# A change to a kernel

A Trainium2 kernel in raw Bass. Each change is traced through the code before it is run; then its result is given, and at the end why.

## The inputs

The reference program's inputs, by name, type and shape:

~~~text
x: float32 [16, 64, 256]
ctx_2048: float32 [16, 64, 256]
mask_1xSxS2_ff0: float32 [1, 64, 64]
g_xattn: float32 [4]
g_ffn: float32 [4]
L0_xattn_Wq: float32 [256, 2048]
L0_xattn_bq: float32 [2048]
L0_xattn_Wk: float32 [256, 512]
L0_xattn_bk: float32 [512]
L0_xattn_Wv: float32 [256, 512]
L0_xattn_bv: float32 [512]
L0_xattn_Wo: float32 [2048, 256]
L0_xattn_qn_w: float32 [128]
L0_xattn_kn_w: float32 [128]
L0_ffn_gate_weight: float32 [32, 256]
L0_ffn_gate_up_proj: float32 [32, 192, 256]
L0_ffn_down_proj: float32 [32, 256, 96]
L0_ffn_similarity: float32 [32, 32]
L1_xattn_Wh: float32 [2, 128, 128]
L1_xattn_wg_w: float32 [256, 256]
L1_xattn_wo_w: float32 [256, 256]
L1_xattn_gn_gamma: float32 [256]
L1_xattn_gn_beta: float32 [256]
L1_ffn_gate_w: float32 [704, 256]
L1_ffn_up_w: float32 [704, 256]
L1_ffn_down_w: float32 [256, 704]
L1_ffn_gate_s: float32 [704]
L1_ffn_up_s: float32 [704]
L1_ffn_down_s: float32 [256]
L2_xattn_Wq: float32 [256, 256]
L2_xattn_bq: float32 [256]
L2_xattn_Wkv: float32 [256, 512]
L2_xattn_bkv: float32 [512]
L2_xattn_Wp: float32 [256, 256]
L2_xattn_bp: float32 [256]
L2_ffn_gate_w: float32 [16, 256]
L2_ffn_w_gate: float32 [16, 256, 176]
L2_ffn_w_up: float32 [16, 256, 176]
L2_ffn_w_down: float32 [16, 176, 256]
L2_ffn_sw_gate: float32 [256, 352]
L2_ffn_sw_up: float32 [256, 352]
L2_ffn_sw_down: float32 [352, 256]
L3_xattn_ln_w: float32 [256]
L3_xattn_ln_b: float32 [256]
L3_xattn_wq: float32 [2048, 256]
L3_xattn_wq_scale: float32 []
L3_xattn_q_in_scale: float32 [256]
L3_xattn_wqx: float32 [2048, 256]
L3_xattn_wqx_scale: float32 []
L3_xattn_qx_in_scale: float32 [256]
L3_xattn_wk: float32 [1024, 256]
L3_xattn_wk_scale: float32 []
L3_xattn_k_in_scale: float32 [256]
L3_xattn_wv: float32 [1024, 256]
L3_xattn_wv_scale: float32 []
L3_xattn_v_in_scale: float32 [256]
L3_xattn_w_kv_x: float32 [2048, 256]
L3_xattn_qln_w: float32 [128]
L3_xattn_qln_b: float32 [128]
L3_xattn_kln_w: float32 [128]
L3_xattn_kln_b: float32 [128]
L3_xattn_qxln_w: float32 [128]
L3_xattn_qxln_b: float32 [128]
L3_xattn_kxln_w: float32 [128]
L3_xattn_kxln_b: float32 [128]
L3_xattn_wproj: float32 [256, 4096]
L3_xattn_proj_w_scale: float32 []
L3_xattn_proj_in_scale: float32 []
L3_xattn_proj_smooth: float32 [4096]
L3_ffn_router_w: float32 [8, 256]
L3_ffn_gate_up_proj: float32 [8, 256, 1024]
L3_ffn_down_proj: float32 [8, 512, 256]
L3_ffn_shared_gate_w: float32 [256, 512]
L3_ffn_shared_up_w: float32 [256, 512]
L3_ffn_shared_down_w: float32 [512, 256]
~~~

## The kernel

This version passes the check below. Parts that the changes do not touch are left out, as marked.

~~~python
from contextlib import ExitStack, contextmanager
import numpy as np
import concourse.bass as bass
from concourse import mybir
F32 = mybir.dt.float32
BF16 = mybir.dt.bfloat16
F32R = mybir.dt.float32r
U16 = mybir.dt.uint16
U32 = mybir.dt.uint32
ALU = mybir.AluOpType
ACT = mybir.ActivationFunctionType
X, XY = mybir.AxisListType.X, mybir.AxisListType.XY
P = 128
BATCH, SEQ, HID = 16, 64, 256
TOK = BATCH * SEQ
NT = TOK // P
KC = HID // P
HD = 128
NH = 16
HALF = TOK // 2
# ... lines 21 to 24 left out
    def __init__(self, eng, sem, base=0):
        self.eng, self.sem, self.base, self.n, self.per = eng, sem, base, 0, 0
    def add(self, ins):
        self.n += 1
        ins.then_inc(self.sem, 1)
    def join(self):
        self.eng.wait_ge(self.sem, self.base + self.n)
    def after(self, ins):
        self.add(ins)
        self.join()
class Core:
# ... lines 36 to 38 left out
        self.psum = ctx.enter_context(nc.psum_tensor("psum", [P, 8, 512], F32))
# ... lines 40 to 44 left out
        self.identb = self.sb(ctx, "identb", [P, P], BF16)
# ... lines 46 to 54 left out
    def sb(self, ctx, name, shape, dt=F32):
        self.count += 1
        return ctx.enter_context(self.nc.sbuf_tensor(f"{name}_{self.count}", shape, dt))
    def sem(self, ctx, name):
        self.count += 1
        s = self.stage.enter_context(self.nc.semaphore(f"{name}_{self.count}"))
        self.used.append(s)
        return s
# ... lines 63 to 69 left out
                def _(pool):
                    nums = [s.num for s in self.used]
                    pool.sem_clear(range(min(nums), max(nums) + 1))
# ... lines 73 to 79 left out
        def _(sp):
            sp.dma_start(c.norm[:], d["ctx_2048"].rearrange("(t p) d -> p t d", p=P)).then_inc(c.ctx_in, 16)
            sp.dma_start(c.resid[:], d["x"].rearrange("(t p) d -> p t d", p=P)).then_inc(c.x_in, 16)
        @block.scalar
        def _(act):
            act.dma_start(c.gate_raw[:, 0:4], d["g_xattn"].partition_broadcast(P)).then_inc(c.gates_in, 16)
            act.dma_start(c.gate_raw[:, 4:8], d["g_ffn"].partition_broadcast(P)).then_inc(c.gates_in, 16)
# ... lines 87 to 93 left out
            def _(sp):
                sp.wait_ge(c.x_in, 16)
            @block.scalar
            def _(act):
                act.wait_ge(c.gates_in, 32)
                nc.scalar.activation(c.gate[:], c.gate_raw[:], ACT.Tanh).then_inc(gates_ready, 1)
                act.wait_ge(c.ctx_in, 16)
            @block.vector
            def _(dve):
                nc.vector.memset(c.mhalf[:], -0.5).then_inc(consts, 1)
            @block.gpsimd
            def _(pool):
                nc.gpsimd.memset(c.ident[:], 0.0).then_inc(ident_set, 1)
                pool.wait_ge(ident_set, 1)
                nc.gpsimd.affine_select(out=c.ident[:], in_=c.ident[:], compare_op=ALU.not_equal, fill=1.0, base=0,
                                        pattern=[[-1, P]], channel_multiplier=1).then_inc(ident_set, 1)
                pool.wait_ge(ident_set, 2)
                nc.gpsimd.tensor_copy(c.identb[:], c.ident[:]).then_inc(ident_ready, 1)
# ... lines 112 to 115 left out
        stored = c.sem(st, "stored")
        with nc.Block() as block:
            @block.sync
            def _(sp):
                sp.dma_start(out.rearrange("(t p) d -> p t d", p=P), c.resid[:]).then_inc(stored, 16)
                sp.wait_ge(stored, 16)
# ... lines 122 to 137 left out
        transposed, stored = c.sem(st, "transposed"), c.sem(st, "stored")
        with nc.Block() as block:
            @block.tensor
            def _(pe):
                pe_transpose_tokens(c, pe, src, None, transposed)
            @block.scalar
            def _(act):
                act_store_transposed(c, act, dst, transposed, stored)
def layernorm(c, src, dst, dstT, eps=1e-5, clear=None):
    nc, halves = c.nc, (range(0, NT // 2), range(NT // 2, NT))
    with ExitStack() as st:
        chain_s, pool_s, var_ready, rstd_ready, shift_ready, norm_ready, transposed, stored, ln_cleared = (
            c.sem(st, n) for n in ("ln_chain", "ln_pool", "var_ready", "rstd_ready", "shift_ready", "norm_ready",
                                   "transposed", "stored", "ln_cleared"))
        late_ready = c.sem(st, "late_ready")
# ... lines 153 to 186 left out
            def _(act):
                act.wait_ge(shift_ready, 1)
                for t in halves[0]:
                    nc.scalar.activation(dst[:, t, :], src[:, t, :], ACT.Identity, scale=c.rstd[:, t:t + 1],
                                         bias=c.shift[:, t:t + 1]).then_inc(norm_ready, 1)
                if dstT is not None:
                    act_store_transposed(c, act, dstT, transposed, stored)
            if dstT is not None:
                @block.tensor
                def _(pe):
                    pe_transpose_tokens(c, pe, dst, (norm_ready, late_ready), transposed)
# ... lines 198 to 206 left out
            def _(sp):
                for b in range(2):
                    sp.dma_start(self.wgu[:, b], gu[b]).then_inc(self.gu_in[b], 16)
                    sp.dma_start(self.wd[:, b], dn[b]).then_inc(self.dn_in[b], 16)
# ... lines 211 to 222 left out
            def _(sp):
                sp.sem_inc(dn_ready, 4)
                with sp.Fori(1, chunks // unroll) as i:
                    for u in range(unroll):
                        j, b = unroll * i + u, u % 2
                        sp.wait_ge(dn_ready, 2 * j + 2)
                        sp.dma_start(wgu[:, b], gu[bass.ds(j, 1)].rearrange("o p k f -> p (o k) f")
                                     ).then_inc(gu_in[b], 16)
                        sp.dma_start(wd[:, b], dn[bass.ds(j, 1)].rearrange("o p k -> p (o k)")
                                     ).then_inc(dn_in[b], 16)
# ... lines 233 to 305 left out
            def _(dve):
                if col_scale is not None:
                    nc.vector.tensor_tensor(acc[:], acc[:], col_scale[:].unsqueeze(1).to_broadcast([P, NT, HID]),
                                            ALU.mult).then_inc(scaled_s, 1)
                    dve.wait_ge(scaled_s, 1)
                nc.vector.scalar_tensor_tensor(out=c.resid[:], in0=acc[:], scalar=c.gate[:, gate:gate + 1],
                                               in1=c.resid[:], op0=ALU.mult, op1=ALU.add).then_inc(added, 1)
def softmax_rows(c, dve, chain, logits, p, small, exp_go, exp_done, n, turn=1):
# ... lines 314 to 340 left out
    nc, d, E, K, S = c.nc, c.dram, 32, 8, 4
# ... lines 342 to 364 left out
        add = c.sb(st, "add", [P, NT, S])
        with nc.Block() as block:
            @block.sync
            def _(sp):
                sp.wait_ge(bd_ready, 1)
                for j in range(S):
                    sp.dma_start(simbd[j * E:(j + 1) * E, j * E:(j + 1) * E],
                                 d["L0_ffn_similarity"]).then_inc(sim_in, 16)
            @block.gpsimd
            def _(pool):
                nc.gpsimd.iota(iota[:], pattern=[[1, E]], base=0, channel_multiplier=0,
                               allow_small_or_imprecise_dtypes=True).then_inc(consts, 1)
# ... lines 377 to 391 left out
            def _(act):
                act.wait_ge(exp_go, 1)
                nc.scalar.activation(p[:], p[:], ACT.Exp).then_inc(exp_done, 1)
                act.wait_ge(oh_turned, 1)
                for h in range(2):
                    nc.scalar.activation(secT[:, 4 * h:4 * h + 4, :],
                                         c.psum[:, 1 + h, :].rearrange("p (t n) -> p t n", t=4),
                                         ACT.Copy).then_inc(oh_stored, 1)
# ... lines 400 to 444 left out
    last = c.nc.tensor.matmul(out, before[:], mask[:], start=True, stop=False)
    for s in range(NT - 1):
        last = c.nc.tensor.matmul(out[:, s + 1:NT, :], ones[:], mask[:, s:s + 1, :].to_broadcast([P, NT - 1 - s, n]),
                                  start=False, stop=s == NT - 2)
    return last
def router2(c, weight, put, get, widx):
    nc, d, E, K, CAP = c.nc, c.dram, 16, 4, 128
    with ExitStack() as st:
        consts, chain_s, logits_ready, exp_go, exp_done, mask_ready, rank_ready = (c.sem(st, n) for n in (
            "consts", "chain", "logits_ready", "exp_go", "exp_done", "mask_ready", "rank_ready"))
# ... lines 455 to 457 left out
        before = c.sb(st, "before", [P, P], BF16)
# ... lines 459 to 487 left out
            def _(pe):
                pe_logits(c, pe, wr, 0, E).then_inc(logits_ready, 1)
                pe.wait_ge(consts, 7)
                pe.wait_ge(mask_ready, 1)
                slots_before(c, pe, 1, before, ones, mask, E).then_inc(rank_ready, 1)
            @block.scalar
            def _(act):
                act.wait_ge(exp_go, 1)
                nc.scalar.activation(p[:], p[:], ACT.Exp).then_inc(exp_done, 1)
# ... lines 497 to 529 left out
        consts, chain_s, logits_ready, top_ready, exp_done, scaled, rank_ready, mask_ready = (c.sem(st, n) for n in (
            "consts", "chain", "logits_ready", "top_ready", "exp_done", "scaled", "rank_ready", "mask_ready"))
# ... lines 532 to 540 left out
        before = c.sb(st, "before", [P, P], BF16)
# ... lines 542 to 561 left out
            def _(pe):
                pe_logits(c, pe, wr, 7, E).then_inc(logits_ready, 1)
                pe.wait_ge(consts, 6)
                pe.wait_ge(mask_ready, 1)
                slots_before(c, pe, 1, before, ones, mask, E)
                for t in range(NT):
                    last = nc.tensor.matmul(c.psum[:, 2, 0:E], ones[:], mask[:, t, :], start=t == 0, stop=t == NT - 1)
                last.then_inc(rank_ready, 1)
            @block.scalar
            def _(act):
                act.wait_ge(top_ready, 1)
                nc.scalar.activation(sig[:, 0, :], top[:, :, 0], ACT.Exp, scale=-1.0).then_inc(exp_done, 1)
# ... lines 574 to 614 left out
        turned, stored, comb_out, h_read, silu_done, products, h_done, outputs, added = (c.sem(st, n) for n in (
            "turned", "stored", "comb_out", "h_read", "silu_done", "products", "h_done", "outputs", "added"))
# ... lines 617 to 626 left out
            def _(pe):
                for t in range(NT):
                    last = nc.tensor.transpose(c.psum[0:experts, t // 4, t % 4 * P:(t % 4 + 1) * P], comb[:, t, :],
                                               c.ident[:])
                last.then_inc(turned, 1)
            @block.scalar
            def _(act):
                act.wait_ge(turned, 1)
                nc.scalar.activation(combT[:], c.psum[0:experts, 0:2, :].rearrange("p b n -> p (b n)"), ACT.Copy
                                     ).then_inc(stored, 1)
            @block.sync
            def _(sp):
                sp.wait_ge(stored, 1)
                sp.dma_start(d["L0_comb"], combT[:]).then_inc(comb_out, 16)
# ... lines 641 to 656 left out
                run_tiles(sp, [("L", u, 0) for u in range(group)], {"L": fetch}, count=steps)
# ... lines 658 to 682 left out
            def _(act):
                def silu(i, v):
                    act.wait_ge(products, units * i + v + 1)
                    nc.scalar.activation(sg[:, v % 2], c.psum[:, v % 2 * 2, :], ACT.Silu).then_inc(silu_done, 1)
                run_tiles(act, [("S", v, 0) for v in range(units)], {"S": silu}, count=steps)
# ... lines 688 to 700 left out
                run_tiles(dve, [("H", v, 0) for v in range(units)], {"H": hidden}, count=steps)
# ... lines 702 to 723 left out
    rows = tiles * P
# ... lines 725 to 754 left out
                def _(pe):
                    for n, (lo, hi) in enumerate(groups):
                        for k in range(KC):
                            for t in range(lo, hi):
                                last = nc.tensor.transpose(c.psum[:, 2 * n + k, (t - lo) * P:(t - lo + 1) * P],
                                                           xg[:, t, k * P:(k + 1) * P], c.ident[:])
                            last.then_inc(turned, 1)
                @block.scalar
                def _(act):
                    for n, (lo, hi) in enumerate(groups):
                        act.wait_ge(turned, 2 * n + 1)
                        nc.scalar.activation(xgT[:, 0, lo * P:hi * P], c.psum[:, 2 * n, 0:(hi - lo) * P],
                                             ACT.Copy).then_inc(stored, 1)
                @block.vector
                def _(dve):
                    for n, (lo, hi) in enumerate(groups):
                        dve.wait_ge(turned, 2 * n + 2)
                        nc.vector.tensor_copy(xgT[:, 1, lo * P:hi * P], c.psum[:, 2 * n + 1, 0:(hi - lo) * P]
                                              ).then_inc(stored, 1)
# ... lines 774 to 784 left out
                def _(pool):
                    for m in range(unroll, tiles):
                        pool.wait_ge(outputs, m - unroll + 1)
                        fetch(m)
# ... lines 789 to 812 left out
                def _(act):
                    def silu(i, u):
                        m = unroll * i + u
                        act.wait_ge(products, m + 1)
                        nc.scalar.activation(sg[:, u].rearrange("p n t -> p (n t)"), gates(u), ACT.Silu
                                             ).then_inc(silu_done, 1)
                    run_tiles(act, [("S", u, 0) for u in range(unroll)], {"S": silu}, count=tiles // unroll)
# ... lines 820 to 830 left out
                    run_tiles(dve, delayed("H", "Y", unroll), {"H": hidden, "Y": store}, count=tiles // unroll)
                @block.sync
                def _(sp):
                    def send(i, u):
                        m = unroll * i + u
                        sp.wait_ge(y_stored, m + 1)
                        sp.dma_start(ys[bass.ds(m, 1)].rearrange("o p d -> p (o d)"), xg[:, m, :]
                                     ).then_inc(y_out, 16)
                    run_tiles(sp, [("O", u, 0) for u in range(unroll)], {"O": send}, count=tiles // unroll)
                    sp.wait_ge(y_out, 16 * tiles)
        with ExitStack() as inner:
            back = c.sb(inner, "back", [P, NT, choices, HID])
            chain_s = c.sem(st, "chain")
# ... lines 844 to 846 left out
                def _(pool):
                    for t in range(NT):
                        for k in range(choices):
                            nc.gpsimd.indirect_dma_start(
                                back[:, t, k, :], None, ys.rearrange("t p d -> (t p) d"),
                                bass.IndirectOffsetOnAxis(ap=get[:, t, k:k + 1], axis=0)).then_inc(gathered[t], 16)
# ... lines 853 to 871 left out
        def _(pool):
            nc.gpsimd.memset(zeros[:], 0.0).then_inc(cleared, 1)
        @block.sync
        def _(sp):
            sp.wait_ge(cleared, 1)
            sp.dma_start(c.dram[name + "_slots"][0:tiles * P].rearrange("(t p) d -> p t d", p=P),
                         zeros[:].unsqueeze(1).to_broadcast([P, tiles, HID])).then_inc(slots_zeroed, 16)
# ... lines 879 to 885 left out
    d, K, tiles = c.dram, 4, 16
# ... lines 887 to 932 left out
def run_tiles(eng, steps, do, chain=None, before=None, count=NT, peel_last=False):
# ... lines 934 to 951 left out
        chain.base, chain.n = first + (count - 1) * per, 0
# ... lines 953 to 956 left out
def heads_attention(c, steps, sources, blocks, units, kv_heads, eps, w_out, out_scale, mask=None, quant=None):
# ... lines 958 to 962 left out
    NQ = 4 if NN % 4 == 0 else NN
    per_kv = NH // G
    scale = HD ** -0.5
# ... lines 966 to 1127 left out
                    v.tensor_tensor(dst, ps[:, j % 2, :], b["bias"], ALU.add).then_inc(evacuated, 1)
# ... lines 1129 to 1237 left out
def load(c, st, waits, name, shape, src=None):
# ... lines 1239 to 1247 left out
            def _(sp):
                for buf, src in waits[0::2]:
                    sp.dma_start(buf[:], src).then_inc(self.sp_in, 16)
            @block.scalar
            def _(act):
                for buf, src in waits[1::2]:
                    act.dma_start(buf[:], src).then_inc(self.act_in, 16)
# ... lines 1255 to 1257 left out
            def _(sp):
                sp.wait_ge(self.sp_in, 16 * len(self.waits[0::2]))
            @block.scalar
            def _(act):
                act.wait_ge(self.act_in, 16 * len(self.waits[1::2]))
# ... lines 1263 to 1266 left out
def attn0(c, before):
    with ExitStack() as st:
# ... lines 1269 to 1273 left out
        bias = c.sb(st, "bias", [P, 6, 512])
# ... lines 1275 to 1287 left out
        qT = c.sb(st, "qT", [P, 2, NH, SEQ])
        kT = c.sb(st, "kT", [P, 4, P])
# ... lines 1290 to 1292 left out
        blocks += [dict(src="x", w=wq[:, :, 512 * b:512 * b + 512], normed=True, bias=bias[:, b],
                        dst=by_head(qT, b), wT=norms[:, 0:1], bT=None) for b in range(4)]
# ... lines 1295 to 1298 left out
class Attn3Weights:
# ... lines 1300 to 1313 left out
    def source(self, c, n):
        x, part = self.pieces[n]
        u = self.UNITS[x]
        half, d = u % 2, c.dram
        if part[0] == "q":
            at = 1024 * half + 512 * int(part[1])
            return d["L3_wqx" if u >= 2 else "L3_wq"][:, :, at:at + 512]
        if part[0] == "p":
            at = 8 * u + 4 * int(part[1])
            return d["L3_wproj"][:, at:at + 4, :]
        return d["L3_w" + part][:, :, 512 * half:512 * half + 512]
    def target(self, n, low):
        x, part = self.pieces[n]
        s = x % 2
        if part[0] == "q":
            at = 512 * int(part[1])
            return self.wq[:, s, low, :, at:at + 512]
        if part[0] == "p":
            at = 4 * int(part[1])
# ... lines 1333 to 1338 left out
    def load_kv(self, c, sp, x):
        half = self.UNITS[x] % 2
        for n in range(2):
            at = 1024 * n + 512 * half
# ... lines 1343 to 1346 left out
            def _(sp):
                for n in range(2):
                    self.load(c, sp, n)
                self.load_kv(c, sp, 0)
def attn3(c, before):
    nc, d = c.nc, c.dram
    ps = c.psum
    scale, eps = HD ** -0.5, 1e-5
    with ExitStack() as st:
# ... lines 1356 to 1384 left out
        qT = c.sb(st, "qT", [P, 2, 8, SEQ])
        kT = c.sb(st, "kT", [P, 4, P])
# ... lines 1387 to 1426 left out
        with nc.Block() as block:
            @block.sync
            def _(sp):
                for n in range(2, len(pieces)):
                    if n == number[2, "q0"]:
                        sp.wait_ge(proj_ready, 32)
                        weights.load_kv(c, sp, 2)
                    sp.wait_ge(lo_done, n - 1)
                    weights.load(c, sp, n)
            @block.tensor
            def _(pe):
                def free_ring(use):
                    at = place[use]
# ... lines 1440 to 1498 left out
                def values(n):
# ... lines 1500 to 1502 left out
                    for pair in range(4):
                        for r in range(2):
                            rows = slice(64 * r, 64 * r + 64)
# ... lines 1506 to 1538 left out
            def _(act):
                def evacuate(n, j):
                    act.wait_ge(proj_ready, 4 * n + j + 1)
                    if j < 3:
                        wait(act, turned, 3 * (n - 2) + 3)
                        dst = qs[:, slot(n, (1, 2, 0)[j]), :]
                    else:
                        wait(act, o_ready, n - 2)
                        dst = v[:, n % 3, :]
                    nc.scalar.activation(dst, ps[:, place["P", n, j] % 2, :], ACT.Copy).then_inc(evacuated, 1)
                def store(n, j):
# ... lines 1550 to 1552 left out
                    wait(act, s_ready, n)
                    dst = (kT[:].rearrange("p h (r n) -> p h r n", r=2) if j == 0 else
                           qT[:, :, 4 * j - 4:4 * j, :].rearrange("p r h n -> p h r n"))
                    nc.scalar.activation(dst, ps[:, 2 + m % 2, :].rearrange("p (h r n) -> p h r n", h=4, r=2), ACT.Identity,
                                         scale=norms[:, row, 0:1], bias=norms[:, row, 1:2]).then_inc(stored, 1)
                def exps(n):
                    act.wait_ge(exp_go, n + 1)
                    nc.scalar.activation(probs[:], probs[:], ACT.Exp, scale=scale).then_inc(exp_done, 1)
                def store_probs(n):
                    act.wait_ge(pt_turned, n + 1)
                    wait(act, o_ready, n)
                    nc.scalar.activation(probsT[:].rearrange("p h n -> p (h n)"), ps[:, 5, :], ACT.Copy
                                         ).then_inc(pt_stored, 1)
                def scale_out(n):
                    act.wait_ge(o_ready, n + 1)
                    wait(act, a_ready, n - 1)
                    for h in range(8):
                        col = 8 * units[n // 8] + h
                        last = nc.scalar.activation(y[n % 2][:, h * P:(h + 1) * P].rearrange("p (r n) -> p r n", r=2),
                                                    ps[:, 6:8, h * SEQ:(h + 1) * SEQ], ACT.Copy,
                                                    scale=smooth_inv[:, col:col + 1])
# ... lines 1574 to 1594 left out
                def scale_x(s, half):
                    cols = slice(HALF * half, HALF * half + HALF)
                    act.wait_ge(x_ready, taken_before[s, half])
                    for k in range(KC):
                        nc.scalar.activation(xb[:, 512 * k:512 * k + 512], c.xT[:, k, cols], ACT.Copy,
                                             scale=in_inv[:, s, k:k + 1]).then_inc(x_scaled, 1)
# ... lines 1601 to 1603 left out
                for k in range(KC):
                    nc.scalar.activation(c.xT[:, k, HALF:], c.xT[:, k, HALF:], ACT.Identity, scale=ln[:, 0, k:k + 1],
                                         bias=ln[:, 1, k:k + 1]).then_inc(affine, 1)
# ... lines 1607 to 1629 left out
            def _(pool):
                g, chain = nc.gpsimd, Chain(pool, pool_s)
                def low_part(n):
                    pool.wait_ge(hi_done, n + 1)
                    g.tensor_tensor(weights.target(n, 1), weights.staged(n), weights.target(n, 0).bitcast(F32),
                                    ALU.subtract).then_inc(lo_done, 1)
# ... lines 1636 to 1652 left out
            def _(dve):
                g, chain = nc.vector, Chain(dve, chain_s)
                def round_fp8(out, at, magnitude, ready):
# ... lines 1656 to 1658 left out
                    g.tensor_tensor(out, at, magnitude, ALU.subtract).then_inc(ready, 1)
                def take(s, half):
                    taken = taken_before.get((s, half), 0)
                    cols = slice(HALF * half, HALF * half + HALF)
# ... lines 1663 to 1674 left out
                    at, magnitude = (a.rearrange("p (k n) -> p k n", k=KC) for a in (xb, big))
# ... lines 1676 to 1693 left out
                def less_max(n):
                    dve.wait_ge(s_ready, n + 1)
# ... lines 1696 to 1698 left out
                    g.tensor_tensor(probs[:].rearrange("p (g k) -> p g k", k=64), s, bc(mx[:, 0, :], [P, 8, 64]),
                                    ALU.subtract).then_inc(exp_go, 1)
                def normalise_probs(n):
                    dve.wait_ge(exp_done, n + 1)
# ... lines 1703 to 1706 left out
                def quantise(n):
# ... lines 1708 to 1711 left out
                    at = y[n % 2]
                    chain.after(g.tensor_scalar(at, at, -448.0, 448.0, ALU.max, ALU.min))
                    round_fp8(attnT[:].rearrange("p h n -> p (h n)"), at, big, a_ready)
                def add_out(n):
                    dve.wait_ge(f_ready, n + 1)
                    at = c.resid[:, n % 8, :]
                    g.scalar_tensor_tensor(out=at, in0=ps[:, place["F", n, 0] % 2, 0:HID], scalar=out_scale[:, 0:1], in1=at,
                                           op0=ALU.mult, op1=ALU.add).then_inc(added, 1)
# ... lines 1720 to 1751 left out
def decay_by_key():
    gam = (1.0 - 2.0 ** (-5.0 - np.arange(2, dtype=np.float32))).astype(np.float32)
    at = np.arange(SEQ, dtype=np.float32)
# ... lines 1755 to 1759 left out
def attn1(c, before):
    nc = c.nc
    with ExitStack() as st:
# ... lines 1763 to 1776 left out
        qT = c.sb(st, "qT", [P, 2, TOK])
        kT = c.sb(st, "kT", [P, 2, TOK])
# ... lines 1779 to 1781 left out
        (qk_ready, qk_stored, v_ready, v_stored, s_ready, mix_zero, chain_s, mix_ready, o_ready, o_stored) = (
            c.sem(st, n) for n in ("qk_ready", "qk_stored", "v_ready", "v_stored", "s_ready", "mix_zero", "chain",
                                   "mix_ready", "o_ready", "o_stored"))
        out = c.norm
        with nc.Block() as block:
            @block.tensor
            def _(pe):
# ... lines 1789 to 1804 left out
                for h in range(2):
                    for r in range(2):
# ... lines 1807 to 1810 left out
                        last.then_inc(s_ready, 1)
                pe.wait_ge(mix_ready, 4)
                for t in range(NT):
# ... lines 1814 to 1816 left out
                    if t % 2:
                        last.then_inc(o_ready, 1)
            @block.scalar
            def _(act):
# ... lines 1821 to 1832 left out
                for g in range(4):
                    act.wait_ge(o_ready, g + 1)
# ... lines 1835 to 1837 left out
            def _(dve):
                chain = Chain(dve, chain_s)
                chain.after(nc.vector.memset(mix[:], 0.0))
                for h in range(2):
                    for r in range(2):
                        dve.wait_ge(s_ready, 2 * h + r + 1)
                        rows = slice(64 * r, 64 * r + 64)
# ... lines 1845 to 1854 left out
        (chain2, y_ready, turned, stored, p_ready, added) = (
            c.sem(st, n) for n in ("chain2", "y_ready", "turned", "y_stored", "p_ready", "added"))
        with nc.Block() as block:
# ... lines 1858 to 1871 left out
            def _(pe):
                pe_transpose_tokens(c, pe, normed, (y_ready,), turned)
                for t in range(NT):
                    if t % 2 == 0:
                        pe.wait_ge(stored, t // 2 + 1)
# ... lines 1877 to 1882 left out
            def _(act):
                act_store_transposed(c, act, yT, turned, stored)
LAG2, RING2 = 6, 8
def order2():
    pe, at = [], {"6": "W'", "9": "Y0'", "10": "Y1'"}
# ... lines 1888 to 1894 stand in the diff
        "dve": order(" ".join("M" + h + " " + extra.get(h, "") for h in heads)),
        "pool": order(" ".join("N" + h for h in heads)),
        "sp": order(" ".join("D" + h for h in heads)),
    }
ORDER2 = order2()
def run_flat(steps, do):
    for i in range(NT + 1):
        for what, n, of_last in steps:
            if i >= of_last and i - of_last < NT:
                do[what](i - of_last, n)
def attn2(c, before):
    nc = c.nc
    H, D = NH, 16
    LN255 = float(np.log(255.0))
    with ExitStack() as st:
# ... lines 1910 to 1913 left out
        bias = c.sb(st, "bias", [P, 2, HID])
        w += [(c.router[:, :, 0:16], c.dram["L2_router"]), (c.router[:, :, 16:24], c.dram["L3_router"])]
        w.append((bias[:, 0], c.dram["L2_xattn_bq"].partition_broadcast(P)))
        w.append((bias[:, 1], c.dram["L2_bk"].partition_broadcast(P)))
        bv = load(c, st, w, "L2_bv", [P, KC])
        bp = c.sb(st, "bp", [P, HID])
        w.append((bp, c.dram["L2_xattn_bp"].partition_broadcast(P)))
        loads = Loads(c, w)
        if before is not None:
# ... lines 1923 to 1932 stand in the diff
            parts = c.sb(inner, "parts", [P, 2, NT, H, 4, D], BF16)
            inv = c.sb(inner, "inv", [P, NT, 2, H])
            vT = c.sb(inner, "vT", [P, KC, TOK])
            vb = c.sb(inner, "vb", [P, KC, TOK], BF16)
            (chain_s, pool_s, qk_ready, qk_read, v_ready, vT_ready, vb_ready, parts_ready, turned, stored, v_turned,
             v_stored, query_parts, zeros_set) = (c.sem(inner, n) for n in (
                 "chain", "pool_chain", "qk_ready", "qk_read", "v_ready", "vT_ready", "vb_ready", "parts_ready",
                 "turned", "stored", "v_turned", "v_stored", "query_parts", "zeros_set"))
            with nc.Block() as block:
                @block.tensor
                def _(pe):
# ... lines 1944 to 1950 left out
                    for n, (m, half) in enumerate((m, f) for m in range(KC) for f in range(2)):
                        pe.wait_ge(qk_read, n + 1)
                        for k in range(KC):
                            last = nc.tensor.matmul(c.psum[:, n, :], wkv[:, k, HID + m * P:HID + (m + 1) * P],
                                                    c.ctxT[:, k, half * HALF:(half + 1) * HALF], start=k == 0,
                                                    stop=k == KC - 1)
                        last.then_inc(v_ready, 1)
                    for n in range(2 * NT):
# ... lines 1959 to 1961 left out
                            pe.wait_ge(query_parts, 3)
                            pe.wait_ge(zeros_set, 2)
                        b = 6 + n % 2
# ... lines 1965 to 1974 stand in the diff
                    for t in range(NT):
                        for m in range(KC):
                            last = nc.tensor.transpose(pb[:, t // 4, t % 4 * HID + m * P:t % 4 * HID + (m + 1) * P],
                                                       vb[:, m, t * P:(t + 1) * P], c.identb[:])
# ... lines 1979 to 1981 left out
                def _(act):
                    for m in range(KC):
                        act.wait_ge(v_ready, 2 * m + 2)
                        nc.scalar.activation(vT[:, m, :], c.psum[:, 2 * m:2 * m + 2, :].rearrange("p b n -> p (b n)"),
                                             ACT.Identity, bias=bv[:, m:m + 1]).then_inc(vT_ready, 1)
                    act.wait_ge(parts_ready, 1)
                    for f in range(3):
                        nc.scalar.activation(parts[:, 1, :, :, f, :],
                                             qk[:, :, 0, :].rearrange("p t (h d) -> p t h d", d=D),
                                             ACT.Copy).then_inc(query_parts, 1)
# ... lines 1992 to 1998 stand in the diff
                    for g in range(2):
# ... lines 2000 to 2005 stand in the diff
                        nc.gpsimd.memset(parts[:, s, :, :, 3, :], 0.0).then_inc(zeros_set, 1)
                @block.vector
                def _(dve):
                    g, chain = nc.vector, Chain(dve, chain_s)
                    for t in range(NT):
                        dve.wait_ge(qk_ready, t + 1)
                        g.tensor_tensor(qk[:, t], c.psum[:, t, :].rearrange("p (s n) -> p s n", s=2), bias[:],
                                        ALU.add).then_inc(qk_read, 1)
                    dve.wait_ge(qk_read, NT)
                    chain.after(g.tensor_scalar(qk[:, :, 0, :], qk[:, :, 0, :], D ** -0.5, None, ALU.mult))
                    flat = qk[:].rearrange("p t s (h d) -> p (t s h) d", d=D)
                    steps, inverse = sq[:].rearrange("p t s h -> p (t s h)"), inv[:].rearrange("p t s h -> p (t s h)")
# ... lines 2018 to 2023 stand in the diff
                    keys = qk[:, :, 1, :].rearrange("p t (h d) -> p t h d", d=D)
                    chain.after(g.tensor_tensor(keys, keys, bc(sq[:, :, 1, :], [P, NT, H, D]), ALU.mult))
                    for f in range(3):
                        dst = parts[:, 0, :, :, f, :]
                        chain.after(g.tensor_copy(dst, keys))
                        if f < 2:
                            chain.after(g.tensor_tensor(keys, keys, dst, ALU.subtract))
                    dve.sem_inc(parts_ready, 1)
                    for m in range(KC):
                        dve.wait_ge(vT_ready, m + 1)
                        chain.after(g.tensor_reduce(sv[:, 0, m:m + 1], vT[:, m, :], X, ALU.max,
                                                    apply_absolute_value=True))
# ... lines 2036 to 2039 left out
                                                    ALU.add))
                        chain.add(g.tensor_scalar(sv[:, 0, m:m + 1], sv[:, 0, m:m + 1], 2.0 ** 33, None, ALU.mult))
# ... lines 2042 to 2055 stand in the diff
        pi = c.sb(st, "pi", [P, RING2, TOK], U16)
        pT = c.sb(st, "pT", [P, RING2, TOK], BF16)
        o = c.sb(st, "o", [P, HID])
        oT = c.sb(st, "oT", [P, KC, P])
        with nc.Block() as block:
# ... lines 2061 to 2073 stand in the diff
                    if h == 0:
                        wait(pe, o_scaled, i)
                    for k in range(NT):
                        last = nc.tensor.matmul(c.psum[:, 6, h * D:(h + 1) * D], pT[:, h % RING2, k * P:(k + 1) * P],
                                                v[:, k, h * D:(h + 1) * D], start=k == 0, stop=k == NT - 1)
                    last.then_inc(v_done, 1)
                def turn_out(i, _):
                    pe.wait_ge(o_scaled, i + 1)
# ... lines 2082 to 2094 left out
            def _(sp):
                def turn(i, h):
                    sp.wait_ge(exp_done, i * H + h + 1)
                    wait(sp, v_done, i * H + h - RING2 + 1)
                    sp.dma_start_transpose(pT[:, h % RING2, :].rearrange("p (k q) -> p k q", k=NT),
                                           pi[:, h % RING2, :].bitcast(BF16)).then_inc(turned[h % RING2], 16)
                run_flat(ORDER2["sp"], {"D": turn})
            @block.scalar
            def _(act):
                def exps(i, h):
                    act.wait_ge(m_ready, i * H + h + 1)
# ... lines 2106 to 2112 stand in the diff
                    for k in range(KC):
                        last = nc.scalar.activation(oT[:, k, :], c.psum[:, 7, k * P:(k + 1) * P], ACT.Copy,
                                                    scale=sv[:, 0, k:k + 1])
                    last.then_inc(ot_stored, 1)
                run_flat(ORDER2["act"], {"X": exps, "Z": store_out})
            @block.gpsimd
# ... lines 2119 to 2146 stand in the diff
                def invert_last(i, _):
                    dve.wait_ge(exp_done, i * H + H)
                    chain.after(g.reciprocal(esum[:, 1, 8:16], esum[:, 0, 8:16]))
                def scale_out(i, _):
                    dve.wait_ge(v_done, i * H + H)
                    g.tensor_tensor(o[:].rearrange("p (h d) -> p h d", d=D),
                                    c.psum[:, 6, 0:HID].rearrange("p (h d) -> p h d", d=D),
                                    bc(esum[:, 1, :], [P, H, D]), ALU.mult).then_inc(o_scaled, 1)
                def add_out(i, _):
                    dve.wait_ge(y_ready, i + 1)
                    at = c.resid[:, i, :]
                    chain.after(g.scalar_tensor_tensor(out=at, in0=c.psum[:, 7, HID:2 * HID], scalar=c.gate[:, 2:3],
                                                       in1=at, op0=ALU.mult, op1=ALU.add))
# ... lines 2160 to 2168 stand in the diff
    with ExitStack() as ctx:
        c = Core(nc, ctx, dram)
        parts, before = [], start
        for s in range(4):
            if 2 * s in STAGES:
                parts.append((attention[s], before))
                before = None
            if 2 * s + 1 in STAGES:
                if before is not None:
                    parts.append((before,))
# ... lines 2179 to 2188 left out
def laid_out(i):
# ... lines 2190 to 2192 left out
    def rows(w):
# ... lines 2194 to 2197 left out
    def cols(w, f):
# ... lines 2199 to 2255 left out
def kernel(**inputs):
# ... lines 2257 to 2260 left out
    for name, a in laid_out(inputs).items():
        a = np.ascontiguousarray(a)
        arrays[f"in_{name}"] = a
        dram[name] = nc.dram_tensor(f"in_{name}", a.shape, mybir.dt.from_np(a.dtype), kind="ExternalInput").ap()
    out = nc.dram_tensor("out", (TOK, HID), F32, kind="ExternalOutput").ap()
    for name, tiles, spare in (("L2", 16, 4 * TOK), ("L3", 15, 0)):
        dram[name + "_slots"] = nc.dram_tensor(name + "_slots", (tiles * P + spare, HID), F32, kind="Internal").ap()
        dram[name + "_outs"] = nc.dram_tensor(name + "_outs", (tiles, P, HID), F32, kind="Internal").ap()
    dram["L0_comb"] = nc.dram_tensor("L0_comb", (32, TOK), F32, kind="Internal").ap()
# ... lines 2270 to 2272 left out
~~~

## The check

Each version is built for the chip and then run in the instruction-level simulator with its race detector on. The run must end, and the outputs must be finite and agree with the reference within bounds. A version can fail by a data race, a semaphore race, a deadlock, NaN or inf, wrong values, a read of memory that it has not written, or a refusal by the build. The simulator fills memory that was never written with NaN and refuses most reads of bytes that still belong to an earlier tile.

## Change 1, to the kernel above

~~~diff
--- before.py
+++ after.py
@@ -1888,7 +1888,7 @@
     for h in range(NH):
         pe += [f"S{h}", f"A{h - LAG2}" if h >= LAG2 else f"A{h - LAG2 + NH}'", at.get(str(h), "")]
     heads = [str(h) for h in range(NH)]
-    extra = {"3": "J' L", "5": "O'", "10": "I K", "12": "F'"}
+    extra = {"3": "J'", "5": "O'", "10": "I", "12": "F'"}
     return {
         "pe": order(" ".join(pe)),
         "act": order(" ".join("X" + h + (" Z'" if h == "5" else "") for h in heads)),
@@ -1923,10 +1923,12 @@
             before(c)
         layernorm(c, c.resid, c.norm, c.xT)
         loads.finish()
-        qT = c.sb(st, "qT", [P, H // 2, TOK], BF16)
-        kT = c.sb(st, "kT", [P, H // 2, TOK], BF16)
+        qT = c.sb(st, "qT", [P, 2, H // 2, TOK], BF16)
+        kT = c.sb(st, "kT", [P, H, HALF], BF16)
+        swapped = c.sem(st, "swapped")
         v = c.sb(st, "v", [P, NT, HID], BF16)
         sq = c.sb(st, "sq", [P, NT, 2, H])
+        less = c.sb(st, "less", [P, NT, H])
         sv = c.sb(st, "sv", [P, 2, KC])
         with ExitStack() as inner:
             qk = c.sb(inner, "qk", [P, NT, 2, HID])
@@ -1965,10 +1967,10 @@
                         if n >= 2:
                             pe.wait_ge(stored, n - 1)
                         dst = c.psum[:, b, :].bitcast(BF16)
-                        for g in range(H // 2):
-                            last = nc.tensor.transpose(
-                                dst[:, g * P:(g + 1) * P],
-                                parts[:, s, t, 2 * g:2 * g + 2, :, :].rearrange("p h f d -> p (h f d)"), c.identb[:])
+                        for g in range(8):
+                            block = (parts[:, 1, t, 2 * g:2 * g + 2, :, :].rearrange("p h f d -> p (h f d)") if s else
+                                     parts[:, 0, t // 2:t // 2 + 5:4, 8 * (t % 2) + g, :, :].rearrange("p a f d -> p a (f d)"))
+                            last = nc.tensor.transpose(dst[:, g * P:(g + 1) * P], block, c.identb[:])
                         last.then_inc(turned, 1)
                     pe.wait_ge(vb_ready, KC)
                     pb = c.psum[:, 4:6, :].bitcast(BF16)
@@ -1992,7 +1994,8 @@
                     for n in range(2 * NT):
                         s, t = 1 - n // NT, n % NT
                         act.wait_ge(turned, n + 1)
-                        nc.scalar.activation((qT if s else kT)[:, :, t * P:(t + 1) * P],
+                        nc.scalar.activation(qT[:, 0, :, t * P:(t + 1) * P] if s else
+                                             kT[:, 8 * (t % 2):8 * (t % 2) + 8, t // 2 * P:(t // 2 + 1) * P],
                                              c.psum[:, 6 + n % 2, :].bitcast(BF16).rearrange("p (g n) -> p g n", g=8),
                                              ACT.Copy).then_inc(stored, 1)
                     pb = c.psum[:, 4:6, :].bitcast(BF16)
@@ -2000,6 +2003,14 @@
                         act.wait_ge(v_turned, g + 1)
                         nc.scalar.activation(v[:, 4 * g:4 * g + 4, :], pb[:, g, :].rearrange("p (t n) -> p t n", t=4),
                                              ACT.Copy).then_inc(v_stored, 1)
+                @block.sync
+                def _(sp):
+                    for half in range(2):
+                        cols = slice(half * HALF, half * HALF + HALF)
+                        sp.wait_ge(stored, 4 * half + 4)
+                        for r in range(2):
+                            sp.dma_start(qT[64 * r:64 * r + 64, 1, :, cols], qT[64 - 64 * r:128 - 64 * r, 0, :, cols]
+                                         ).then_inc(swapped, 16)
                 @block.gpsimd
                 def _(pool):
                     for s in range(2):
@@ -2018,6 +2029,7 @@
                     chain.after(g.tensor_reduce(steps, flat, X, ALU.max, apply_absolute_value=True))
                     chain.after(g.tensor_scalar(steps, steps, 1 / 127.0, 1e-8, ALU.mult, ALU.max))
                     chain.after(g.reciprocal(inverse, steps))
+                    chain.add(g.tensor_scalar(less[:], sq[:, :, 0, :], -1.0, None, ALU.mult))
                     chain.after(g.tensor_tensor(flat, flat, bc(inverse, [P, NT * 2 * H, D]), ALU.mult))
                     chain.after(g.tensor_scalar(qk[:], qk[:], ROUND, ROUND, ALU.add, ALU.subtract))
                     dve.sem_inc(parts_ready, 1)
@@ -2042,14 +2054,12 @@
                         g.tensor_scalar(vb[:, m, :], vT[:, m, :], ROUND, 2.0 ** 100, ALU.subtract, ALU.mult
                                         ).then_inc(vb_ready, 1)
                     chain.after(g.tensor_scalar(bp[:], bp[:], c.gate[:, 2:3], None, ALU.mult))
-        (chain_s, early_ready, late_ready, s_ready, max_ready, m_ready, exp_done, v_done, o_ready, o_scaled,
+        (chain_s, s_ready, max_ready, m_ready, exp_done, v_done, o_ready, o_scaled,
          ot_ready, ot_stored, y_ready, y_added) = (c.sem(st, n) for n in (
-             "chain", "early_ready", "late_ready", "s_ready", "max_ready", "m_ready", "exp_done", "v_done",
+             "chain", "s_ready", "max_ready", "m_ready", "exp_done", "v_done",
              "o_ready", "o_scaled", "ot_ready", "ot_stored", "y_ready", "y_added"))
         turned = [c.sem(st, f"turned{b}") for b in range(RING2)]
         rounds = NH // RING2
-        qt = c.sb(st, "qt", [P, H // 2, P], BF16)
-        sqt = c.sb(st, "sqt", [P, 2, H])
         m = c.sb(st, "m", [P, H])
         nb = c.sb(st, "nb", [P, H])
         esum = c.sb(st, "esum", [P, 2, H])
@@ -2061,13 +2071,14 @@
             @block.tensor
             def _(pe):
                 def scores(i, h):
-                    rows = slice(64 * (h % 2), 64 * (h % 2) + 64)
-                    if h % 8 == 0:
-                        pe.wait_ge(late_ready if h else early_ready, i + 1)
+                    if h == 0 and i % 4 == 0:
+                        pe.wait_ge(swapped, 32 * (i // 4 + 1))
                     wait(pe, exp_done, i * H + h - 2)
                     for f in range(2):
-                        last = nc.tensor.matmul(c.psum[:, 2 * ((i * H + h) % 3) + f, :], qt[rows, h // 2, :],
-                                                kT[rows, h // 2, f * HALF:(f + 1) * HALF], start=True, stop=True)
+                        rows = slice(64 * f, 64 * f + 64)
+                        last = nc.tensor.matmul(c.psum[:, 2 * ((i * H + h) % 3) + f, :],
+                                                qT[rows, int(h % 2 != f), h // 2, i * P:(i + 1) * P], kT[rows, h, :],
+                                                start=True, stop=True)
                     last.then_inc(s_ready, 1)
                 def values(i, h):
                     pe.wait_ge(turned[h % RING2], 16 * (rounds * i + h // RING2 + 1))
@@ -2106,7 +2117,7 @@
                     wait(act, turned[h % RING2], 16 * (rounds * i + h // RING2))
                     nc.scalar.activation(pi[:, h % RING2, :],
                                          c.psum[:, 2 * ((i * H + h) % 3):2 * ((i * H + h) % 3) + 2, :].rearrange("p b n -> p (b n)"),
-                                         ACT.Exp, scale=sqt[:, 0, h:h + 1], bias=nb[:, h:h + 1],
+                                         ACT.Exp, scale=sq[:, i, 0, h:h + 1], bias=nb[:, h:h + 1],
                                          accum_out=esum[:, 0, h:h + 1]).then_inc(exp_done, 1)
                 def store_out(i, _):
                     act.wait_ge(ot_ready, i + 1)
@@ -2119,28 +2130,16 @@
             def _(pool):
                 def less_biggest(i, h):
                     pool.wait_ge(max_ready, i * H + h + 1)
-                    nc.gpsimd.tensor_scalar(nb[:, h:h + 1], m[:, h:h + 1], sqt[:, 1, h:h + 1], LN255, ALU.mult,
+                    nc.gpsimd.tensor_scalar(nb[:, h:h + 1], m[:, h:h + 1], less[:, i, h:h + 1], LN255, ALU.mult,
                                             ALU.add).then_inc(m_ready, 1)
                 run_flat(ORDER2["pool"], {"N": less_biggest})
             @block.vector
             def _(dve):
                 g = nc.vector
-                def take(t, half, ready):
-                    heads = slice(8 * half, 8 * half + 8)
-                    now = sq[:, bass.ds(t, 1), 0, heads].rearrange("p o h -> p (o h)")
-                    chain.add(g.tensor_copy(sqt[:, 0, heads], now))
-                    chain.add(g.tensor_scalar(sqt[:, 1, heads], now, -1.0, None, ALU.mult))
-                    g.tensor_copy(qt[:, 4 * half:4 * half + 4], qT[:, 4 * half:4 * half + 4, bass.ds(t * P, P)]
-                                  ).then_inc(ready, 1)
-                    chain.join()
                 def biggest(i, h):
                     dve.wait_ge(s_ready, i * H + h + 1)
                     g.tensor_reduce(m[:, h:h + 1], c.psum[:, 2 * ((i * H + h) % 3):2 * ((i * H + h) % 3) + 2, :], XY, ALU.max
                                     ).then_inc(max_ready, 1)
-                def take_next(i, _):
-                    take((i + 1) % NT, 0, early_ready)
-                def take_late(i, _):
-                    take(i, 1, late_ready)
                 def invert_first(i, _):
                     dve.wait_ge(exp_done, i * H + 8)
                     chain.after(g.reciprocal(esum[:, 1, 0:8], esum[:, 0, 0:8]))
@@ -2160,9 +2159,7 @@
                     g.tensor_tensor(at, at, bp[:], ALU.add).then_inc(y_added, 1)
                 chain = Chain(dve, chain_s)
                 dve.sem_inc(y_added, 1)
-                take(0, 0, early_ready)
-                run_flat(ORDER2["dve"], {"M": biggest, "I": invert_first, "J": invert_last, "K": take_next,
-                                         "L": take_late, "O": scale_out, "F": add_out})
+                run_flat(ORDER2["dve"], {"M": biggest, "I": invert_first, "J": invert_last, "O": scale_out, "F": add_out})
 STAGES = tuple(range(8))
 def build(nc, dram, out):
     attention, feed_forward = (attn0, attn1, attn2, attn3), (ffn0, ffn1, ffn2, ffn3)
~~~

### Trace

1. The diff, in order.
 - ORDER2: "L" and "K" leave the vector order.
 - Buffers: `qT` becomes [P, 2, 8, TOK], `kT` becomes [P, 16, HALF], and `less` [P, NT, H] and the semaphore `swapped` are new.
 - Transposes: key blocks now pair tiles t//2 and t//2+4 of one head (banks 6 and 7).
 - Activation stores: targets follow the new `qT` and `kT` layouts.
 - SP: four DMAs fill `qT[:, 1]`, each adding 16 to `swapped`.
 - Vector: `less` is computed.
 - `early_ready`, `late_ready`, `qt` and `sqt` go.
 - `scores` uses row half f for key half f.
 - Exp takes `sq[:, i, 0, h]`, Pool takes `less[:, i, h]`, and `take` goes.

2. Key layout. For n=8, t=0, g=0 the block is `parts[:, 0, 0:5:4, 0]`, which is tiles 0 and 4. Transposed, partitions 0-63 hold tile 0 and 64-127 hold tile 4. It goes to `kT[:, 0:8, 0:128]`. For t=5 the tiles are 2 and 6, the heads 8-15 and the columns 256-383. For t=7 the slice 3:8:4 gives tiles 3 and 7. So `kT[64f:64f+64, h, :]` is keys 512f to 512f+511 of head h, and all 16 heads × 4 column blocks are written. The bank order matches the old token order.

3. Does the transpose operand stay legal? `p a f d -> p a (f d)` merges only contiguous dims (16 and 1), leaving [P, 2, 64] with 128 columns per partition. Partitions come from dim 0 and the later dims are element steps, as the Trainium skill's SBUF page requires. Whether the builder insists on a flat operand is not visible; an unequal step is an ordinary pattern. The local name `block` lives inside `_(pe)` and does not disturb the decorators.

4. Are tiles t//2+4 written when t=0 is turned? The vector engine writes `parts[:, 0, :, :, f, :]` for all tiles in one instruction per f, then increments `parts_ready`. The lines 1959 to 1961 that wait for this are only partly printed. Of the vector engine's writes, the new read needs nothing beyond the complete key set, since no per-tile increment exists.

5. Query copies. `qT[:, 0]` holds head h on rows 64(h%2), slot h//2. DMA r=0 writes rows 0-63 of version 1 from rows 64-127; r=1 does the reverse. In `scores`, f=0, h=0 picks version 0 at rows 0-63; f=1, h=0 picks version 1 at rows 64-127, copied from rows 0-63, which is head 0. For h=1, f=0 takes version 1 and f=1 takes version 0. Values and row ranges agree. Both operands start at partition 64f.

6. PSUM in `scores`. The two matmuls are different row tiles and write banks 2k and 2k+1, so they do not meet in one bank. Reuse three heads later is held by `wait(pe, exp_done, i * H + h - 2)`: for head 3 the wait is 1, meaning the exp of head 0 has read both banks. A bank 2k+f always sees row half f.

7. Source side of the swap. `sp.wait_ge(stored, 4 * half + 4)`: queries are n=0..7, so 4 covers tiles 0-3, columns 0-511, and 8 covers tiles 4-7. The activation engine issues these stores in that order and its queue is strict FIFO. `stored` has no other printed increment. The sources are therefore complete.

8. Destination side of the swap. SP issues DMAs D0 and D1 (half 0), waits only for `stored` 8, then issues D2 and D3 (half 1). No line waits on `swapped` between them. All four add 16 to one semaphore, total 64. PE waits 32 at i=0, h=0 and 64 at i=4, h=0.

9. Can 32 be met without D0 and D1 complete? Each DMA of 64 partitions runs on 16 engines, each posting its own +1. The Trainium skill's DMA page says that completion is not FIFO per issuing engine and that two DMAs in flight on one semaphore let the later one's early completions fill the earlier one's count. For example, 15 engines may have posted two increments each for D0 and D1 (30) and two more for D2, while the last engine still owes D0 and D1. Then `swapped` is 32 and PE reads `qT[64:128, 1, 0, 0:128]` with rows still unwritten.

10. Does anything else close it? The block boundary lies between issue and wait, but SP leaving its block has only issued its DMAs; this kernel elsewhere adds explicit waits such as `sp.wait_ge(stored, 16)` before leaving. The removed `early_ready` did not touch these DMAs. In practice the key transposes and value work intervene, so the four copies may well have landed already, but that is timing and no line orders it. Other streams here use a semaphore per slot (`gu_in[b]`, `turned[h % RING2]`, `gathered[t]`) or wait for the whole total (`y_out`). The wait for 64 is sound.

11. Removed waits. `take` ordered `sqt` and `qt` reuse; both buffers are gone. `sq` and `less` are written in the earlier block and read-only afterwards. `less` is issued by `chain.add` after the joined reciprocal, and the following `chain.after` joins both. `nb[:, h]` and `m[:, h]` are rewritten at i+1 only after `s_ready`, which needs exps far past head h of i.

12. Order strings. "I" at head 10 and "J'" at head 3 keep their positions, with `chain.after` joining on its own. `y_added` is untouched.

13. Space. `qT` grows by 16 KiB, `kT` stays at 16 KiB, `less` adds 512 B, and `qt` (2 KiB) and `sqt` leave. The total cannot be formed from the printed lines.

14. Weighing. Layout, banks and the remaining waits hold. The one open place is `pe.wait_ge(swapped, 32 * (i // 4 + 1))` at i=0, which increments from D2 and D3 can help meet. It is the first use of `swapped`, so a semaphore race is the likely first report. The chance of passing lies in the checker treating same-queue DMAs as ordered or seeing the count already complete.

Verdict before the run: it fails with a semaphore race (chance of passing: 36 in 100).

### Result

The version was refused by the build.

~~~text
AssertionError: matmul: the stationary operand (lhsT) lowers to [[16384, 128], [4096, 2], [1, 64]], which must be a [K, M] pattern with exactly one free dimension (got 3 dims including the partition dim); slice or rearrange lhsT so its free dims merge (the compiler back end: "RHS AP can only have one free dimension")
  line 2267, in kernel: build(nc, dram, out)
  line 2183, in build: part[0](c, *part[1:])
  line 1944, in attn2: @block.tensor
  line 1973, in _: last = nc.tensor.transpose(dst[:, g * P:(g + 1) * P], block, c.identb[:])
~~~

## Trying a fix

The message says the stationary operand of the transpose is `[[16384, 128], [4096, 2], [1, 64]]`, three dims where two are allowed. It is the new key `block`: in `parts` one tile is 16 * 4 * 16 = 1024 elements, so the slice `t // 2:t // 2 + 5:4` steps 4096, while each 64-element run of one head is contiguous. 4096 is not 64, so no rearrange merges them. Step 3 called this pattern ordinary. A repair can put tiles b and b+4 of one head next to each other in memory. Writing key run (tile 4a+b, head h) at run 32b+2h+a does so: block (t, g) then starts at run 16t+2g, which is `parts[:, 0, t, 2 * g:2 * g + 2]`, the query form. The writer is the place, since a whole 128-row transpose stays and the fp32 split stays as it is.

~~~diff
--- before.py
+++ after.py
@@ -1969,6 +1969,5 @@
                         dst = c.psum[:, b, :].bitcast(BF16)
                         for g in range(8):
-                            block = (parts[:, 1, t, 2 * g:2 * g + 2, :, :].rearrange("p h f d -> p (h f d)") if s else
-                                     parts[:, 0, t // 2:t // 2 + 5:4, 8 * (t % 2) + g, :, :].rearrange("p a f d -> p a (f d)"))
+                            block = parts[:, s, t, 2 * g:2 * g + 2, :, :].rearrange("p h f d -> p (h f d)")
                             last = nc.tensor.transpose(dst[:, g * P:(g + 1) * P], block, c.identb[:])
                         last.then_inc(turned, 1)
@@ -2037,8 +2036,11 @@
                     chain.after(g.tensor_tensor(keys, keys, bc(sq[:, :, 1, :], [P, NT, H, D]), ALU.mult))
                     for f in range(3):
-                        dst = parts[:, 0, :, :, f, :]
-                        chain.after(g.tensor_copy(dst, keys))
-                        if f < 2:
-                            chain.after(g.tensor_tensor(keys, keys, dst, ALU.subtract))
+                        pairs = parts[:, 0, :, :, f, :].rearrange("p t h d -> p (t h) d").rearrange(
+                            "p (b h a) d -> p a b h d", b=4, a=2)
+                        for a in range(2):
+                            dst, part = pairs[:, a], keys[:, 4 * a:4 * a + 4]
+                            chain.after(g.tensor_copy(dst, part))
+                            if f < 2:
+                                chain.after(g.tensor_tensor(part, part, dst, ALU.subtract))
                     dve.sem_inc(parts_ready, 1)
                     for m in range(KC):
~~~

Each transpose now reads 128 contiguous elements, and each vector write keeps three free dims with steps 2048, 128 and 1. The zeroed slot 3 of every run is the same set of bytes, and `parts_ready` still rises after the joins. The new risk is the double rearrange. The larger one is hidden behind the build: steps 8 and 9 found that D2 and D3 can help `swapped` reach 32, ordered neither after the wait nor after the counted increments, so a semaphore race is likely next. Chance of passing: 25 in 100.

The patched version failed with a semaphore race.

~~~text
SemaphoreRace: PE (I-3473) waits for semaphore $254 swapped_243 >= 32, which can be met by SP (I-3364) (incremented it to 16), SP (I-3365) (incremented it to 32) and also by SP (I-3367) (incremented it to 48), SP (I-3368) (incremented it to 64): on hardware the wait may pass after either.
~~~

### A second try, on top of the first

The first fault is gone: the kernel builds and runs, and the race that steps 8 and 9 found now shows. PE's wait on `swapped_243` for 32 is meant for I-3364 and I-3365, the two half-0 copies, but I-3367 and I-3368, the half-1 copies, can also meet it. SP issues them after `sp.wait_ge(stored, 8)` alone. Their increments are ordered neither after PE's wait nor after the 32 it counts, and the engines of a DMA finish apart. A repair has to order the half-1 increments behind the first 32. An SP wait on `swapped` at the end of each half does that: 32 is reached only by both half-0 copies, and half 1 is issued after it. A semaphore per half would serve too, but takes another semaphore.

~~~diff
--- before.py
+++ after.py
@@ -2011,4 +2011,5 @@
                             sp.dma_start(qT[64 * r:64 * r + 64, 1, :, cols], qT[64 - 64 * r:128 - 64 * r, 0, :, cols]
                                          ).then_inc(swapped, 16)
+                        sp.wait_ge(swapped, 32 * half + 32)
                 @block.gpsimd
                 def _(pool):
~~~

At SP's wait for 32 only the two half-0 copies have been issued, so the count is exact; at 64 all four count. PE's 32 is then safe, because later increments follow the counted ones. No cycle arises: the copies need only `stored`, which does not depend on `swapped`. What remains is a fault that the race report hid, such as wrong values from the new key order in `parts`, which the run has not yet judged. Chance of passing: 87 in 100.

The patched version passed the check.

The run confirms the count: SP waits for 32 before it issues the half-1 copies, which cures the race (the patched version was not run on a chip). The overlap of the two halves' copies is given up, and the second round's wait for 64 is more than PE's race needed. "the copies need only `stored`" is false: after the patch the half-1 copies also need `swapped` at 32. Nor does every repair have to order the half-1 increments behind the first 32: with a semaphore per half, they could not meet PE's first wait at all. The key order in `parts` passed together with this wait.

## Why change 1 failed

The first rule comes from the build's message: the stationary operand of a TensorE matmul may have one free dimension, and a transpose computes in.T @ identity, so its input is that operand. Before the change, key and query blocks alike took two neighbouring heads of one tile, which merge into one run.

The second rule is the race detector's, and the Trainium skill's DMA page gives its ground. An increment that a wait did not count is safe when ordered after that wait or after the increments it counted. Before the change there were no swap copies: `take` made `qt` on the vector engine.

On a chip. The build refuses this version, so no program exists and nothing reaches a chip.

The trace in hindsight. Step 3 went wrong. It wrote down the decisive shape, "leaving [P, 2, 64]", noted that a need for a flat operand was not visible, and closed with "an unequal step is an ordinary pattern". It relied on the general rule that later dims are element steps, and never asked which matmul operand `block` becomes. The printed code held a clue: every other transpose input shown is one contiguous run, including the query branch's `(h f d)`. The layout part of step 14's "Layout, banks and the remaining waits hold" falls with it, and so does its claim that the wait on `swapped` is "The one open place".

The verdict named the semaphore race, which the build's refusal hid in this version. The first try's run then reported it at the wait for 32, as steps 8 to 10 had reasoned.

To carry over. When a change regroups what a TensorE transpose or matmul (outside DoubleRow) takes as its stationary operand, compute the element steps of its free dims and check that they merge into one; a pair of contiguous slices of more than one element whose step differs from the inner run's length is refused by the build.
